# Conditioned residual stack of grouped convolutions and attention-weighted channel mixes

A Trainium2 kernel in raw Bass, and a series of changes to it. Each change is traced through the code, then its result is given.

The kernel runs 32 images through a grouped nine-tap convolution, a per-image channel matrix formed from two attention-weighted mixes, and a second grouped convolution, with biases computed from conditioning vectors. Four of the five engines run a software pipeline in which one step handles different images at different stages; the first and last steps are unrolled and the middle ones run in a hardware loop. The sync engine issues the image loads, relays and stores, the tensor engine does matmuls and transposes into the eight PSUM banks of `ps`, the scalar and vector engines evacuate banks and split values into high and low parts, and GpSimd prepares the second convolution's taps and zeroes the halos. Several SBUF buffers are doubled by image parity, and the setup work borrows buffers and banks that the pipeline uses later. Order between engines comes from explicit semaphores, whose wait values in the pipeline are mostly computed from the step index.

## The inputs

The reference program's inputs, by name, type and shape:

~~~text
x: float32 [32, 128, 2048]
cond_128: float32 [32, 128]
fside_S_0: float32 [128]
L0_cond_weight: float32 [128, 32, 9]
L0_cond_c_weight: float32 [128, 128]
L1_cond_W0: float32 [128, 128]
L1_cond_b0: float32 [128]
L1_cond_W1: float32 [128, 128]
L1_cond_b1: float32 [128]
L1_cond_W2: float32 [128, 8]
L1_cond_b2: float32 [8]
L1_cond_weight: float32 [8, 128, 128, 1]
L1_cond_bias_k: float32 [8, 128]
L2_cond_W0: float32 [128, 128]
L2_cond_b0: float32 [128]
L2_cond_W1: float32 [128, 128]
L2_cond_b1: float32 [128]
L2_cond_W2: float32 [128, 8]
L2_cond_b2: float32 [8]
L2_cond_weight: float32 [8, 128, 128, 1]
L2_cond_bias_k: float32 [8, 128]
L3_cond_weight: float32 [128, 32, 9]
L3_cond_c_weight: float32 [128, 128]
~~~

## The kernel

This version passes the check below.

~~~python
from contextlib import ExitStack
import concourse.bass as bass
from concourse import mybir
F32 = mybir.dt.float32
F32R = mybir.dt.float32r
ALU = mybir.AluOpType
ACT = mybir.ActivationFunctionType
AX = mybir.AxisListType
N, C, L = 32, 128, 2048
G = 4
GC = C // G
TAPS, PAD = 9, 4
PH = C // GC
S = L // PH
JB = 3
SLOTS = PH * JB + PH - 1
FIRST = PH - 1
K = 8
D = 128
DMA = 16
RELAY = G * DMA
ATT = 2 * K
BIAS = 2 * G + 1
def conditioned_residual_kernel(nc, x, cond, side, conv0_w, ctx0_w, mix1, mix2, conv3_w, ctx3_w, out):
    ctx = ExitStack()
    with ctx:
        def sb(name, shape, dt=F32):
            return ctx.enter_context(nc.sbuf_tensor(name, shape, dt))
        def sem(name):
            return ctx.enter_context(nc.semaphore(name))
        x_in = [sb(f"x_in{i}", [C, L]) for i in range(2)]
        x_phase = sb("x_phase", [C, PH, S])
        x_tap = sb("x_tap", [C, G, S])
        x_hi = [sb(f"x_hi{i}", [C, G, S + 2], F32R) for i in range(2)]
        x_lo = [sb(f"x_lo{i}", [C, G, S + 2], F32R) for i in range(2)]
        y_tap = sb("y_tap", [C, G, S])
        y_phase = sb("y_phase", [C, PH, S])
        y_hi = sb("y_hi", [C, PH, S], F32R)
        y_lo = sb("y_lo", [C, PH, S], F32R)
        z_phase = sb("z_phase", [C, PH, S])
        z_tap = sb("z_tap", [C, G, S])
        z_hi = [sb(f"z_hi{i}", [C, G, S + 2], F32R) for i in range(2)]
        z_lo = [sb(f"z_lo{i}", [C, G, S + 2], F32R) for i in range(2)]
        out_sb = [sb(f"out_sb{i}", [C, L]) for i in range(2)]
        taps0_hi = sb("taps0_hi", [C, JB, G, C], F32R)
        taps0_lo = sb("taps0_lo", [C, JB, G, C], F32R)
        taps3_hi = sb("taps3_hi", [C, JB, G, C], F32R)
        taps3_lo = sb("taps3_lo", [C, JB, G, C], F32R)
        mix1_w = sb("mix1_w", [C, K, C])
        mix2_wT = sb("mix2_wT", [C, K, C])
        mat1 = sb("mat1", [C, C])
        mat2T = sb("mat2T", [C, C])
        acc1 = sb("acc1", [C, C])
        acc2 = sb("acc2", [C, C])
        prod_hi = sb("prod_hi", [C, C], F32R)
        prod_lo = sb("prod_lo", [C, C], F32R)
        att_tab = sb("att_tab", [C, N, ATT])
        att_cur = [sb(f"att_cur{i}", [C, ATT]) for i in range(2)]
        agg = sb("agg", [C, 2, N])
        bias_tab = sb("bias_tab", [C, N + 2, BIAS])
        bias_cur = [sb(f"bias_cur{i}", [C, BIAS]) for i in range(2)]
        ident = sb("ident", [C, C])
        ones = sb("ones", [GC, C])
        o0, o1 = out_sb[0], out_sb[1]
        padded0 = o0[:, 0:GC * SLOTS].rearrange("o (c k) -> o c k", k=SLOTS)
        conv0_in = o0[:, 480:480 + GC * TAPS].rearrange("o (c k) -> o c k", k=TAPS)
        padded3 = o0[:, 768:768 + GC * SLOTS].rearrange("o (c k) -> o c k", k=SLOTS)
        conv3_in = o0[:, 1248:1248 + GC * TAPS].rearrange("o (c k) -> o c k", k=TAPS)
        side_rep = [o0[0:1, 1536:2048], z_phase[0:1, 3, :]]
        windows = [b[:, :, :].rearrange("c p s -> c (p s)")[:, 0:JB * PH * C]
                   .rearrange("o (j q m) -> o j q m", j=JB, q=PH) for b in (z_phase, z_tap)]
        z3 = z_tap[:, 3, :]
        ctx_in = [z3[:, 128 * l:128 * l + 128] for l in range(2)]
        condT = z3[:, 256:256 + N]
        cond_in = z3[0:N, 288:416]
        ctx_rep = [o1[:, 512 * l:512 * l + 512] for l in range(2)]
        side_in = sb("side_in", [1, C])[:, :]
        mlp_w = [[o1[:, 1024 + 256 * l + 128 * m:1152 + 256 * l + 128 * m] for m in range(2)] for l in range(2)]
        mlp_b = [[o1[:, 1536 + 2 * l + m:1537 + 2 * l + m] for m in range(2)] for l in range(2)]
        key_w = [o1[:, 1544 + K * l:1544 + K * l + K] for l in range(2)]
        key_b = [o1[0:1, 1560 + K * l:1560 + K * l + K] for l in range(2)]
        bias_k = [o1[0:K, 1576 + 128 * l:1704 + 128 * l] for l in range(2)]
        hid = [[o1[:, 1832 + 32 * (2 * l + m):1864 + 32 * (2 * l + m)] for m in range(2)] for l in range(2)]
        mixed_terms = o0[:, 0:N * K].rearrange("c (n k) -> c n k", k=K)
        mixed_sum = o0[:, 480:480 + N]
        soft = sb("soft", [N, 64])
        att_exp = [soft[:, K * l:K * l + K] for l in range(2)]
        att = [soft[:, 16 + K * l:16 + K * l + K] for l in range(2)]
        att_max = [soft[:, 32 + l:33 + l] for l in range(2)]
        att_sum = [soft[:, 34 + l:35 + l] for l in range(2)]
        att_inv = [soft[:, 36 + l:37 + l] for l in range(2)]
        attT_sb = sb("attT_sb", [K, 2, N])
        spread = sb("spread", [N, N, 2 * K])
        mix2_in = y_phase[:, :, :].rearrange("c p s -> c (p s)")[:, 0:K * C].rearrange("o (k i) -> o k i", i=C)
        ps = ctx.enter_context(nc.psum_tensor("ps", [C, 8, 512], F32))
        conv_w_in = [sem(f"conv_w_in{l}") for l in range(2)]
        ctx_w_in = [sem(f"ctx_w_in{l}") for l in range(2)]
        cond_arrived = sem("cond_arrived")
        side_arrived = sem("side_arrived")
        hidden_w_in = [sem(f"hidden_w_in{m}") for m in range(2)]
        hidden_b_in = sem("hidden_b_in")
        key_arrived = sem("key_arrived")
        bias_k_in = sem("bias_k_in")
        mix1_arrived = sem("mix1_arrived")
        mix2_arrived = sem("mix2_arrived")
        ident_step = sem("ident_step")
        padded_step = [sem(f"padded_step{l}") for l in range(2)]
        windows_cut = [sem(f"windows_cut{l}") for l in range(2)]
        windows_done = [sem(f"windows_done{l}") for l in range(2)]
        taps_hi_done = [sem(f"taps_hi_done{l}") for l in range(2)]
        taps_lo_done = [sem(f"taps_lo_done{l}") for l in range(2)]
        condT_psum = sem("condT_psum")
        condT_done = sem("condT_done")
        ctxT_psum = sem("ctxT_psum")
        ctx_rep_done = sem("ctx_rep_done")
        bias_psum = sem("bias_psum")
        bias_tab_done = sem("bias_tab_done")
        hidden_psum = sem("hidden_psum")
        hidden_done = sem("hidden_done")
        logits_psum = sem("logits_psum")
        max_done = sem("max_done")
        exp_done = sem("exp_done")
        att_step = sem("att_step")
        spread_done = sem("spread_done")
        attT_psum = sem("attT_psum")
        attT_done = sem("attT_done")
        att_tab_psum = sem("att_tab_psum")
        att_tab_done = sem("att_tab_done")
        agg_psum = sem("agg_psum")
        agg_done = sem("agg_done")
        mixed_psum = sem("mixed_psum")
        mixed_step = sem("mixed_step")
        mix2T_psum = sem("mix2T_psum")
        mix2T_done = sem("mix2T_done")
        halo_done = sem("halo_done")
        x0_halves = [sem(f"x0_half{h}") for h in range(2)]
        x0_relaid = [sem(f"x0_relaid{g}") for g in range(G)]
        x_loaded = [sem(f"x_loaded{i}") for i in range(2)]
        x_phased = sem("x_phased")
        x_relaid = sem("x_relaid")
        x_split = sem("x_split")
        conv0_done = sem("conv0_done")
        y_evac = sem("y_evac")
        y_relaid = sem("y_relaid")
        y_split = sem("y_split")
        mats_step = sem("mats_step")
        cur_done = sem("cur_done")
        prod_done = sem("prod_done")
        prod_split = sem("prod_split")
        mix_done = sem("mix_done")
        z_evac = sem("z_evac")
        z_relaid = sem("z_relaid")
        z_split = sem("z_split")
        conv3_done = sem("conv3_done")
        bias_done = sem("bias_done")
        out_evac = sem("out_evac")
        out_evac_half = sem("out_evac_half")
        out_stored = [sem(f"out_stored{i}") for i in range(2)]
        block = ctx.enter_context(nc.Block())
        def wait(eng, s, value):
            if not isinstance(value, int) or value > 0:
                eng.wait_ge(s, value)
        class Step:
            def __init__(self, half, parity):
                self.half, self.parity, self.i = half, parity, 2 * half + parity
            def has(self, d):
                return not isinstance(self.half, int) or 0 <= self.i + d < N
            def early(self, d):
                return isinstance(self.half, int) and self.i + d < FILL
            def at(self, i):
                return isinstance(self.half, int) and self.i == i
            def par(self, d):
                return (self.parity + d) % 2
            def pair(self, d):
                return self.half + (self.parity + d) // 2
        FILL = 4
        LOOP = (2, (N - 4) // 2)
        def steps(eng, one):
            for i in range(2 * LOOP[0]):
                one(Step(i // 2, i % 2) if i else first)
            with eng.Fori(LOOP[0], LOOP[1]) as half:
                one(Step(half, 0))
                one(Step(half, 1))
            for i in range(2 * LOOP[1], N + 2):
                one(Step(i // 2, i % 2))
        first = Step(0, 0)
        def window_bank(l, j):
            return (j, (4, 5, 7)[j])[l]
        def mix_banks(t):
            return (4, 5, 0, 1) if t.has(0) else (6, 7, 0, 1)
        def x_splits(b):
            return 2 * (b + G)
        @block.sync
        def _(sp):
            def count(value):
                return value if isinstance(value, int) else sp.snap(sp.to_reg(value))
            def load_x(t, d):
                b, read = count(t.i + d), count(t.i + d - 1)
                src = x[b]
                wait(sp, x_phased, read)
                sp.dma_start(x_in[t.par(d)][:, :], src).then_inc(x_loaded[t.par(d)], DMA)
            def relay_x(t, d):
                b = t.i + d
                written, read = count(b + 1), 0 if t is first and d == 0 else count(x_splits(b - 1))
                wait(sp, x_split, read)
                wait(sp, x_phased, written)
                for g in range(G):
                    sp.dma_start(x_tap[:, g, :], x_phase[GC * g:GC * g + GC, :, :])\
                      .then_inc(x0_relaid[g] if t is first and d == 0 else x_relaid, DMA)
            def relay_y(t):
                read, written = count(2 * t.i), [count(G * t.i + g + 1) for g in range(G)]
                wait(sp, y_split, read)
                for g in range(G):
                    wait(sp, y_evac, written[g])
                    sp.dma_start(y_phase[GC * g:GC * g + GC, :, :], y_tap[:, g, :]).then_inc(y_relaid, DMA)
            def relay_z(t):
                written, read = count(2 * t.i), count(2 * (t.i - 1))
                wait(sp, z_evac, written)
                wait(sp, z_split, read)
                for g in range(G):
                    sp.dma_start(z_tap[:, g, :], z_phase[GC * g:GC * g + GC, :, :]).then_inc(z_relaid, DMA)
            def store(t):
                b, written = count(t.i - 3), count(G * PH * (t.i - 2))
                dst = out[b]
                wait(sp, out_evac, written)
                if t.at(N + 1):
                    sp.wait_ge(out_evac_half, PH // 2 * G)
                sp.dma_start(dst, out_sb[t.par(-3)][:, :]).then_inc(out_stored[t.par(-3)], DMA)
            def one(t):
                if t.has(1) and t is not first:
                    relay_x(t, 1)
                if t.has(3):
                    load_x(t, 3)
                if t.has(-3):
                    store(t)
                if t.has(0):
                    relay_y(t)
                if t.has(-1):
                    relay_z(t)
            sp.dma_start(conv0_in, conv0_w).then_inc(conv_w_in[0], DMA)
            for h in range(2):
                sp.dma_start(x_in[0][:, h * L // 2:(h + 1) * L // 2], x[0, :, h * L // 2:(h + 1) * L // 2])\
                  .then_inc(x0_halves[h], DMA)
            relay_x(first, 0)
            load_x(first, 1)
            sp.dma_start(mix2_in, mix2[6].rearrange("k o i -> o k i")).then_inc(mix2_arrived, DMA)
            sp.dma_start(mix1_w[:, :, :], mix1[6].rearrange("k o i -> o k i")).then_inc(mix1_arrived, DMA)
            load_x(first, 2)
            relay_x(first, 1)
            sp.wait_ge(mix2T_psum, 2)
            steps(sp, one)
            b = N - 1
            for g in range(G):
                sp.wait_ge(out_evac, G * PH * b + PH * (g + 1))
                sp.wait_ge(out_evac_half, PH // 2 * (G + g + 1))
                sp.dma_start(out[b, GC * g:GC * g + GC, :], out_sb[b % 2][GC * g:GC * g + GC, :])\
                  .then_inc(out_stored[b % 2], DMA)
            sp.wait_ge(out_stored[0], DMA * (N // 2))
            sp.wait_ge(out_stored[1], DMA * (N // 2 - 1 + G))
        def pad_taps(eng, l, src, dst):
            eng.memset(dst, 0.0).then_inc(padded_step[l], 1)
            eng.wait_ge(conv_w_in[l], DMA)
            eng.wait_ge(padded_step[l], 1)
            eng.tensor_copy(dst[:, :, FIRST:FIRST + TAPS], src).then_inc(padded_step[l], 1)
            eng.wait_ge(ident_step, 2)
            eng.wait_ge(padded_step[l], 2)
            for g in range(G):
                r = slice(GC * g, GC * g + GC)
                eng.tensor_tensor(out=dst[r, :, FIRST + PAD], in0=dst[r, :, FIRST + PAD],
                                  in1=ident[r, GC * g:GC * g + GC], op=ALU.add).then_inc(padded_step[l], 1)
        def cut_windows(eng, l, src):
            eng.wait_ge(padded_step[l], 2 + G)
            for j in range(JB):
                for q in range(PH):
                    a = PH * (j - 1) - q + PAD + FIRST
                    eng.tensor_copy(windows[l][:, j, q, :].rearrange("o (c p) -> o c p", p=PH), src[:, :, a:a + PH])\
                       .then_inc(windows_cut[l], 1)
        @block.gpsimd
        def _(pool):
            pool.memset(ident[:, :], 0.0).then_inc(ident_step, 1)
            pool.wait_ge(ident_step, 1)
            pool.affine_select(out=ident[:, :], in_=ident[:, :], compare_op=ALU.not_equal, fill=1.0, base=0,
                               pattern=[[-1, C]], channel_multiplier=1).then_inc(ident_step, 1)
            pool.memset(ones[:, :], 1.0).then_inc(ident_step, 1)
            pool.memset(bias_tab[:, :, :], 0.0).then_inc(ident_step, 1)
            for l, m in enumerate((mix1, mix2)):
                pool.dma_start(mlp_b[l][0], m[1].rearrange("(c a) -> c a", a=1)).then_inc(hidden_b_in, DMA)
                pool.dma_start(mlp_b[l][1], m[3].rearrange("(c a) -> c a", a=1)).then_inc(hidden_b_in, DMA)
            for l, m in enumerate((mix1, mix2)):
                pool.dma_start(key_w[l], m[4]).then_inc(key_arrived, DMA)
                pool.dma_start(key_b[l], m[5].rearrange("(a k) -> a k", a=1)).then_inc(key_arrived, DMA)
            for buf in x_hi + x_lo + z_hi + z_lo:
                pool.memset(buf[:, :, 0:S + 2:S + 1].bitcast(F32), 0.0).then_inc(halo_done, 1)
            for l, m in enumerate((mix1, mix2)):
                pool.dma_start(bias_k[l], m[7]).then_inc(bias_k_in, DMA)
            pad_taps(pool, 1, conv3_in, padded3)
            cut_windows(pool, 1, padded3)
        HALOS = 8
        @block.scalar
        def _(act):
            def phase_x(t, d):
                b = t.i + d
                act.wait_ge(x_loaded[t.par(d)], DMA * (t.pair(d) + t.par(d)))
                if t is first and d == 1:
                    for g in range(G):
                        act.wait_ge(x0_relaid[g], DMA)
                else:
                    act.wait_ge(x_relaid, RELAY * (b - 1))
                act.activation(x_phase[:, :, :], x_in[t.par(d)][:, :].rearrange("c (s p) -> c p s", p=PH),
                               ACT.Copy).then_inc(x_phased, 1)
            def high_x(t, d):
                b, p = t.i + d, t.par(d)
                act.wait_ge(x_relaid, RELAY * b)
                wait(act, conv0_done, G * (b - 1))
                act.wait_ge(x_split, x_splits(b - 1))
                act.activation(x_hi[p][:, :, 1:S + 1], x_tap[:, :, :], ACT.Copy).then_inc(x_split, 1)
            def copy_bias(t):
                wait(act, y_evac, G * (t.i - 1))
                wait(act, z_evac, 2 * (t.i - 2))
                wait(act, out_evac, G * PH * (t.i - 3))
                act.activation(bias_cur[t.par(0)][:, :], bias_tab[:, t.i, :], ACT.Copy).then_inc(bias_done, 1)
            def evac_y(t, g):
                b = t.i
                if g == 0:
                    act.wait_ge(bias_done, b + 1)
                    wait(act, y_relaid, RELAY * b)
                act.wait_ge(conv0_done, G * b + g + 1)
                act.activation(y_tap[:, g, :], ps[:, g, :], ACT.Identity,
                               bias=bias_cur[t.par(0)][:, g:g + 1]).then_inc(y_evac, 1)
            def evac_z(t):
                b = t.i - 1
                act.wait_ge(bias_done, t.i + 1)
                wait(act, z_relaid, RELAY * b)
                for h in range(2):
                    act.wait_ge(mix_done, PH * b + 2 * h + 2)
                    bank = mix_banks(t)[2 * h]
                    act.activation(z_phase[:, 2 * h:2 * h + 2, :], ps[:, bank:bank + 2, :], ACT.Identity,
                                   bias=bias_cur[t.par(0)][:, 2 * G:BIAS]).then_inc(z_evac, 1)
            def evac_out(t):
                b = t.i - 2
                act.wait_ge(bias_done, t.i + 1)
                wait(act, out_stored[t.par(0)], DMA * t.pair(-2))
                o = out_sb[t.par(0)][:, :].rearrange("c (s p) -> c p s", p=PH)
                for g in range(G):
                    act.wait_ge(conv3_done, G * b + g + 1)
                    mine = PH if t.has(0) else PH // 2
                    for q in range(mine):
                        act.activation(o[GC * g:GC * g + GC, q, :], ps[GC * q:GC * q + GC, 2 + g, :], ACT.Identity,
                                       bias=bias_cur[t.par(0)][GC * q:GC * q + GC, G + g:G + g + 1])\
                           .then_inc(out_evac, PH // mine)
            def taps_high(l, j):
                hi, view = ((taps0_hi, "r g (o q) -> r g q o"), (taps3_hi, "r g (q o) -> r g q o"))[l]
                act.wait_ge(windows_done[l], j + 1)
                act.activation(hi[:, j, :, :].rearrange(view, q=PH),
                               ps[:, window_bank(l, j), :].rearrange("r (q g o) -> r g q o", q=PH, g=G), ACT.Copy)\
                   .then_inc(taps_hi_done[l], 1)
            def gelus(m):
                act.wait_ge(hidden_psum, m + 1)
                act.wait_ge(hidden_b_in, 4 * DMA)
                for l in range(2):
                    act.activation(hid[l][m], ps[:, 6, 64 + 32 * (2 * m + l):96 + 32 * (2 * m + l)], ACT.Gelu,
                                   bias=mlp_b[l][m]).then_inc(hidden_done, 1)
            def one(t):
                if t is not first:
                    if t.at(1):
                        act.wait_ge(bias_tab_done, 3)
                    copy_bias(t)
                    for g in range(G):
                        if t.has(0):
                            evac_y(t, g)
                        if g == 1 and t.early(1):
                            high_x(t, 1)
                        if g == 1 and t.has(2):
                            phase_x(t, 2)
                        if g < JB and t.at(1):
                            taps_high(1, g)
                if t.has(-1):
                    evac_z(t)
                if t.has(-2):
                    evac_out(t)
            act.dma_start(cond_in, cond).then_inc(cond_arrived, DMA)
            act.dma_start(mlp_w[0][0], mix1[0]).then_inc(hidden_w_in[0], DMA)
            act.dma_start(mlp_w[1][0], mix2[0]).then_inc(hidden_w_in[0], DMA)
            act.dma_start(mlp_w[0][1], mix1[2]).then_inc(hidden_w_in[1], DMA)
            act.dma_start(mlp_w[1][1], mix2[2]).then_inc(hidden_w_in[1], DMA)
            act.dma_start(ctx_in[0], ctx0_w).then_inc(ctx_w_in[0], DMA)
            act.dma_start(side_in, side.rearrange("(a c) -> a c", a=1)).then_inc(side_arrived, DMA)
            for j in range(JB):
                taps_high(0, j)
            act.dma_start(ctx_in[1], ctx3_w).then_inc(ctx_w_in[1], DMA)
            act.dma_start(conv3_in, conv3_w).then_inc(conv_w_in[1], DMA)
            gelus(0)
            gelus(1)
            phase_x(first, 1)
            act.wait_ge(max_done, 2)
            for l in range(2):
                act.activation(att_exp[l], ps[0:N, 6, 192 + K * l:192 + K * l + K], ACT.Exp,
                               bias=att_max[l], accum_out=att_sum[l]).then_inc(exp_done, 1)
            high_x(first, 1)
            act.wait_ge(bias_tab_done, 1)
            copy_bias(first)
            evac_y(first, 0)
            evac_y(first, 1)
            evac_y(first, 2)
            for h in range(2):
                act.wait_ge(mix2T_psum, h + 1)
                act.activation(mix2_wT[:, 4 * h:4 * h + 4, :].rearrange("i k o -> i (k o)"), ps[:, 4 + h, :],
                               ACT.Copy).then_inc(mix2T_done, 1)
            evac_y(first, 3)
            phase_x(first, 2)
            steps(act, one)
        @block.vector
        def _(dve):
            def split(done, before, hi, lo, src, high=True):
                if high:
                    dve.tensor_copy(hi, src).then_inc(done, 1)
                dve.wait_ge(done, before + 1)
                dve.tensor_tensor(out=lo, in0=src, in1=hi.bitcast(F32), op=ALU.subtract).then_inc(done, 1)
            def split_x(t, d):
                b, p = t.i + d, t.par(d)
                dve.wait_ge(x_relaid, RELAY * b)
                wait(dve, conv0_done, G * (b - 1))
                split(x_split, x_splits(b - 1), x_hi[p][:, :, 1:S + 1], x_lo[p][:, :, 1:S + 1], x_tap[:, :, :],
                      high=not t.early(d))
            def split_y(t):
                b = t.i
                dve.wait_ge(y_relaid, RELAY * (b + 1))
                wait(dve, mix_done, PH * b)
                split(y_split, 2 * b, y_hi[:, :, :], y_lo[:, :, :], y_phase[:, :, :])
            def split_z(t):
                b, p = t.i - 2, t.par(-2)
                dve.wait_ge(z_relaid, RELAY * (b + 1))
                wait(dve, conv3_done, G * (b - 1))
                split(z_split, 2 * b, z_hi[p][:, :, 1:S + 1], z_lo[p][:, :, 1:S + 1], z_tap[:, :, :])
            def mix_matrices(t):
                b, cur = t.i, att_cur[t.par(0)]
                dve.tensor_copy(cur[:, :], att_tab[:, b, :]).then_inc(cur_done, 1)
                dve.wait_ge(cur_done, b + 1)
                wait(dve, prod_done, b)
                for k in range(K):
                    for l, (w, mat, acc) in enumerate(((mix1_w, mat1, acc1), (mix2_wT, mat2T, acc2))):
                        src, dst = (acc, mat) if k % 2 else (mat, acc)
                        if k:
                            dve.wait_ge(mats_step, 2 * K * b + 2 * (k - 1) + l + 1)
                        dve.scalar_tensor_tensor(out=dst[:, :], in0=w[:, k, :], scalar=cur[:, K * l + k:K * l + k + 1],
                                                 in1=(src if k else ident)[:, :], op0=ALU.mult, op1=ALU.add)\
                           .then_inc(mats_step, 1)
            def split_product(t, d):
                b = t.i + d
                dve.wait_ge(prod_done, b + 1)
                wait(dve, mix_done, PH * b)
                split(prod_split, 2 * b, prod_hi[:, :], prod_lo[:, :], ps[:, 6, 0:C])
            def one(t):
                if t.at(1) or t.at(2):
                    split_product(t, -1)
                if t.at(1):
                    taps_low(1)
                if t.has(-2) and not t.at(N + 1):
                    split_z(t)
                if t.has(1):
                    split_x(t, 1)
                if t.has(-1) and t.has(0) and not (t.at(1) or t.at(2)):
                    split_product(t, -1)
                if t.has(0):
                    mix_matrices(t)
                    split_y(t)
                if t.at(N - 1):
                    split_product(t, 0)
                if t.at(N):
                    split_last_z()
                if not t.has(0):
                    evac_half(t)
            def taps_low(l):
                hi, lo, view = ((taps0_hi, taps0_lo, "r g (o q) -> r g q o"),
                                (taps3_hi, taps3_lo, "r g (q o) -> r g q o"))[l]
                for j in range(JB):
                    dve.wait_ge(taps_hi_done[l], j + 1)
                    dve.tensor_tensor(out=lo[:, j, :, :].rearrange(view, q=PH),
                                      in0=ps[:, window_bank(l, j), :].rearrange("r (q g o) -> r g q o", q=PH, g=G),
                                      in1=hi[:, j, :, :].rearrange(view, q=PH).bitcast(F32), op=ALU.subtract)\
                       .then_inc(taps_lo_done[l], 1)
            def bias_columns(l):
                view = "d (g o q) -> d g q o" if l == 0 else "d (g q o) -> d g q o"
                rep = ctx_rep[l].rearrange(view, g=G, q=PH)
                srep = side_rep[l].rearrange(view, g=G, q=PH)
                for q in range(PH):
                    dve.tensor_copy(rep[:, :, q, :], ps[:, 7, 128 * l:128 * l + 128].rearrange("d (g o) -> d g o", g=G))\
                       .then_inc(ctx_rep_done, 1)
                    dve.tensor_copy(srep[:, :, q, :], side_in.rearrange("d (g o) -> d g o", g=G))\
                       .then_inc(ctx_rep_done, 1)
            def bias_table(l):
                dve.tensor_copy(bias_tab[:, 2 * l:2 * l + N, G * l:G * l + G],
                                ps[:, 7, 256 + 128 * l:384 + 128 * l].rearrange("c (g n) -> c n g", g=G))\
                   .then_inc(bias_tab_done, 1)
            pad_taps(dve, 0, conv0_in, padded0)
            cut_windows(dve, 0, padded0)
            dve.wait_ge(condT_psum, 1)
            dve.tensor_copy(condT, ps[:, 6, 0:N]).then_inc(condT_done, 1)
            for h in range(2):
                dve.wait_ge(x0_halves[h], DMA)
                half = dve.tensor_copy(x_phase[:, :, h * S // 2:(h + 1) * S // 2],
                                       x_in[0][:, h * L // 2:(h + 1) * L // 2].rearrange("c (s p) -> c p s", p=PH))
            half.then_inc(x_phased, 1)
            taps_low(0)
            dve.wait_ge(logits_psum, 1)
            for l in range(2):
                dve.tensor_reduce(out=att_max[l], in_=ps[0:N, 6, 192 + K * l:192 + K * l + K], axis=AX.X, op=ALU.max,
                                  negate=True).then_inc(max_done, 1)
            dve.wait_ge(halo_done, HALOS)
            for g in range(G):
                dve.wait_ge(x0_relaid[g], DMA)
                split(x_split, 2 * g, x_hi[0][:, g, 1:S + 1], x_lo[0][:, g, 1:S + 1], x_tap[:, g, :])
            dve.wait_ge(ctxT_psum, 2)
            dve.wait_ge(side_arrived, DMA)
            bias_columns(0)
            bias_columns(1)
            for l in range(2):
                dve.wait_ge(exp_done, l + 1)
                dve.reciprocal(att_inv[l], att_sum[l]).then_inc(att_step, 1)
                dve.wait_ge(att_step, 2 * l + 1)
                dve.tensor_scalar(att[l], att_exp[l], att_inv[l], None, ALU.mult).then_inc(att_step, 1)
            dve.wait_ge(att_step, 4)
            dve.tensor_tensor(out=spread[:, :, :],
                              in0=soft[:, 16:32].rearrange("n (a k) -> n a k", a=1).to_broadcast([N, N, 2 * K]),
                              in1=ident[0:N, 0:N].rearrange("n (m a) -> n m a", a=1).to_broadcast([N, N, 2 * K]),
                              op=ALU.mult).then_inc(spread_done, 1)
            split_x(first, 1)
            dve.wait_ge(bias_psum, 1)
            dve.wait_ge(ident_step, 4)
            bias_table(0)
            bias_table(1)
            dve.wait_ge(attT_psum, 1)
            dve.tensor_copy(attT_sb[:, :, :], ps[0:K, 6, 256:320].rearrange("k (l n) -> k l n", l=2))\
               .then_inc(attT_done, 1)
            dve.wait_ge(att_tab_psum, 1)
            dve.tensor_copy(att_tab[:, :, :], ps[:, 3, :].rearrange("c (n k) -> c n k", n=N)).then_inc(att_tab_done, 1)
            dve.wait_ge(agg_psum, 1)
            dve.tensor_copy(agg[:, :, :], ps[:, 6, 320:384].rearrange("c (l n) -> c l n", l=2)).then_inc(agg_done, 1)
            dve.wait_ge(mix1_arrived, DMA)
            dve.wait_ge(mix2T_done, 2)
            dve.wait_ge(mixed_psum, 1)
            dve.wait_ge(att_tab_done, 1)
            dve.tensor_tensor(out=mixed_terms, in0=ps[:, 7, 0:N * K].rearrange("c (k n) -> c n k", k=K),
                              in1=att_tab[:, :, K:2 * K], op=ALU.mult).then_inc(mixed_step, 1)
            dve.wait_ge(mixed_step, 1)
            dve.tensor_reduce(out=mixed_sum, in_=mixed_terms, axis=AX.X, op=ALU.add).then_inc(mixed_step, 1)
            dve.wait_ge(agg_done, 1)
            for l in range(2):
                dve.wait_ge(mixed_step, 2 + l)
                dve.tensor_tensor(out=mixed_sum if l == 0 else bias_tab[:, 1:N + 1, 2 * G], in0=mixed_sum,
                                  in1=agg[:, l, :], op=ALU.add).then_inc(mixed_step if l == 0 else bias_tab_done, 1)
            mix_matrices(first)
            split_y(first)
            def evac_half(t):
                b = t.i - 2
                dve.wait_ge(bias_done, t.i + 1)
                dve.wait_ge(out_stored[t.par(0)], DMA * t.pair(-2))
                o = out_sb[t.par(0)][:, :].rearrange("c (s p) -> c p s", p=PH)
                for g in range(G):
                    dve.wait_ge(conv3_done, G * b + g + 1)
                    for q in range(PH // 2, PH):
                        dve.tensor_scalar(o[GC * g:GC * g + GC, q, :], ps[GC * q:GC * q + GC, 2 + g, :],
                                          bias_cur[t.par(0)][GC * q:GC * q + GC, G + g:G + g + 1], None, ALU.add)\
                           .then_inc(out_evac_half, 1)
            def split_last_z():
                b = N - 1
                dve.wait_ge(z_relaid, RELAY * (b + 1))
                dve.wait_ge(conv3_done, G * (b - 1))
                for g in range(G):
                    split(z_split, 2 * (b + g), z_hi[b % 2][:, g, 1:S + 1], z_lo[b % 2][:, g, 1:S + 1], z_tap[:, g, :])
            steps(dve, lambda t: None if t is first else one(t))
        @block.tensor
        def _(pe):
            def conv_tile(g, bank, hi, lo, w_hi, w_lo, done):
                n = 0
                for j in range(JB):
                    for w, a in ((w_hi, hi), (w_hi, lo), (w_lo, hi)):
                        last = pe.matmul(ps[:, bank, :], w[:, j, g, :], a[:, g, j:j + S], start=(n == 0),
                                         stop=(n == 3 * JB - 1))
                        n += 1
                last.then_inc(done, 1)
            def conv0_tile(t, g):
                b = t.i
                if t is first:
                    pe.wait_ge(x_split, 2 * (g + 1))
                elif g == 0:
                    pe.wait_ge(x_split, x_splits(b))
                    wait(pe, z_evac, 2 * (b - 1))
                if g == 2:
                    wait(pe, out_evac, G * PH * (b - 3) + 2 * PH)
                if t.at(1) or t.at(2) and g >= 2:
                    pe.wait_ge(y_evac, G * (b - 1) + g + 1)
                conv_tile(g, g, x_hi[t.par(0)], x_lo[t.par(0)], taps0_hi, taps0_lo, conv0_done)
            def mix(t):
                b = t.i - 1
                pe.wait_ge(y_split, 2 * b + 2)
                pe.wait_ge(prod_split, 2 * b + 2)
                for q in range(PH):
                    bank = mix_banks(t)[q]
                    if q == 0 and t.has(0):
                        wait(pe, out_evac, G * PH * (b - 1))
                    if q == 2 and not t.has(0):
                        pe.wait_ge(z_evac, 2 * b)
                    if q == 2 and t.has(0):
                        pe.wait_ge(y_evac, G * t.i + 2)
                    for n, (w, a) in enumerate(((prod_hi, y_hi), (prod_hi, y_lo), (prod_lo, y_hi))):
                        last = pe.matmul(ps[:, bank, :], w[:, :], a[:, q, :], start=(n == 0), stop=(n == 2))
                    last.then_inc(mix_done, 1)
            def product(t, d):
                b = t.i + d
                pe.wait_ge(mats_step, 2 * K * (b + 1))
                wait(pe, prod_split, 2 * b)
                pe.matmul(ps[:, 6, 0:C], mat1[:, :], mat2T[:, :], start=True, stop=True).then_inc(prod_done, 1)
            def conv3(t):
                b = t.i - 2
                if not t.at(N + 1):
                    pe.wait_ge(z_split, 2 * b + 2)
                for g in range(G):
                    if t.at(N + 1):
                        pe.wait_ge(z_split, 2 * (b + g + 1))
                    if g == 0 and t.has(0):
                        pe.wait_ge(y_evac, G * t.i + 4)
                    if not t.has(0):
                        pe.wait_ge(out_evac, G * PH * (b - 1) + PH * (g + 1))
                        if t.at(N + 1):
                            pe.wait_ge(out_evac_half, 2 * (g + 1))
                    if g == 2 and t.has(0):
                        pe.wait_ge(z_evac, 2 * (b + 1) + 1)
                    conv_tile(g, 2 + g, z_hi[t.par(0)], z_lo[t.par(0)], taps3_hi, taps3_lo, conv3_done)
            def one(t):
                for g in range(G):
                    if t.has(0) and t is not first:
                        conv0_tile(t, g)
                        if t.at(1) and g < JB:
                            tap_windows(1, g)
                    if g == 1 and t.has(-1) and t.has(0):
                        product(t, -1)
                if t.at(1):
                    pe.wait_ge(taps_lo_done[1], JB)
                if t.has(-1):
                    mix(t)
                if t.at(N - 1):
                    product(t, 0)
                if t.has(-2):
                    conv3(t)
            def tap_windows(l, j):
                pe.wait_ge(windows_cut[l], PH * (j + 1))
                if l == 1 and j == 0:
                    pe.wait_ge(mix2T_done, 2)
                if l == 1 and j == 2:
                    pe.wait_ge(bias_tab_done, 3)
                for q in range(PH):
                    last = pe.transpose(ps[:, window_bank(l, j), 128 * q:128 * q + 128], windows[l][:, j, q, :],
                                        ident[:, :])
                last.then_inc(windows_done[l], 1)
            def conv_biases():
                pe.wait_ge(ctx_rep_done, 4 * PH)
                for l in range(2):
                    for g in range(G):
                        o = ps[:, 7, 256 + 128 * l + N * g:256 + 128 * l + N * g + N]
                        pe.matmul(o, ctx_rep[l][:, 128 * g:128 * g + 128], condT, start=True, stop=False)
                        last = pe.matmul(o, side_rep[l][:, 128 * g:128 * g + 128], ones[0:1, 0:N], start=False,
                                         stop=True)
                last.then_inc(bias_psum, 1)
            def hidden(m):
                pe.wait_ge(hidden_w_in[m], 2 * DMA)
                if m == 0:
                    pe.wait_ge(condT_done, 1)
                else:
                    pe.wait_ge(hidden_done, 2)
                for l in range(2):
                    at = 64 + 32 * (2 * m + l)
                    last = pe.matmul(ps[:, 6, at:at + 32], mlp_w[l][m], condT if m == 0 else hid[l][0],
                                     start=True, stop=True)
                last.then_inc(hidden_psum, 1)
            def logits():
                pe.wait_ge(hidden_done, 4)
                pe.wait_ge(key_arrived, 4 * DMA)
                for l in range(2):
                    o = ps[0:N, 6, 192 + K * l:192 + K * l + K]
                    pe.matmul(o, hid[l][1], key_w[l], start=True, stop=False)
                    last = pe.matmul(o, ones[0:1, 0:N], key_b[l], start=False, stop=True)
                last.then_inc(logits_psum, 1)
            pe.wait_ge(ident_step, 3)
            pe.wait_ge(cond_arrived, DMA)
            pe.transpose(ps[:, 6, 0:N], cond_in, ident[0:N, 0:N]).then_inc(condT_psum, 1)
            for j in range(JB):
                tap_windows(0, j)
            hidden(0)
            hidden(1)
            logits()
            for l in range(2):
                pe.wait_ge(ctx_w_in[l], DMA)
                pe.transpose(ps[:, 7, 128 * l:128 * l + 128], ctx_in[l], ident[:, :]).then_inc(ctxT_psum, 1)
            pe.wait_ge(taps_lo_done[0], JB)
            conv0_tile(first, 0)
            conv_biases()
            pe.wait_ge(att_step, 4)
            for l in range(2):
                last = pe.transpose(ps[0:K, 6, 256 + N * l:256 + N * l + N], att[l], ident[0:N, 0:N])
            last.then_inc(attT_psum, 1)
            conv0_tile(first, 1)
            pe.wait_ge(spread_done, 1)
            pe.matmul(ps[:, 3, :], ones[0:N, :], spread[:, :, :].rearrange("n m k -> n (m k)"), start=True, stop=True)\
              .then_inc(att_tab_psum, 1)
            pe.wait_ge(mix2_arrived, DMA)
            for h in range(2):
                for k in range(4):
                    last = pe.transpose(ps[:, 4 + h, 128 * k:128 * k + 128], mix2_in[:, 4 * h + k, :], ident[:, :])
                last.then_inc(mix2T_psum, 1)
            conv0_tile(first, 2)
            pe.wait_ge(attT_done, 1)
            pe.wait_ge(bias_k_in, 2 * DMA)
            for l in range(2):
                last = pe.matmul(ps[:, 6, 320 + N * l:320 + N * l + N], bias_k[l], attT_sb[:, l, :], start=True, stop=True)
            last.then_inc(agg_psum, 1)
            pe.wait_ge(att_tab_done, 1)
            conv0_tile(first, 3)
            pe.wait_ge(agg_done, 1)
            pe.wait_ge(mix2T_done, 2)
            pe.wait_ge(bias_tab_done, 2)
            for k in range(K):
                last = pe.matmul(ps[:, 7, N * k:N * k + N], mix2_wT[:, k, :], agg[:, 0, :], start=True, stop=True)
            last.then_inc(mixed_psum, 1)
            steps(pe, one)
_INS = ['x', 'cond_128', 'fside_S_0', 'L0_cond_weight', 'L0_cond_c_weight',
        'L1_cond_W0', 'L1_cond_b0', 'L1_cond_W1', 'L1_cond_b1', 'L1_cond_W2', 'L1_cond_b2', 'L1_cond_weight',
        'L1_cond_bias_k', 'L2_cond_W0', 'L2_cond_b0', 'L2_cond_W1', 'L2_cond_b1', 'L2_cond_W2', 'L2_cond_b2',
        'L2_cond_weight', 'L2_cond_bias_k', 'L3_cond_weight', 'L3_cond_c_weight']
def kernel(**inputs):
    import numpy as _np
    import concourse.bacc as _bacc
    from concourse import mybir as _mybir
    from concourse.bass_utils import run_bass_kernel_spmd as _run
    nc = _bacc.Bacc("TRN2", target_bir_lowering=False, num_devices=1)
    arrays, a = {}, {}
    for name in _INS:
        v = _np.ascontiguousarray(inputs[name])
        if v.ndim == 4:
            v = v.reshape(v.shape[:3])
        arrays[f"in_{name}"] = v
        a[name] = nc.dram_tensor(f"in_{name}", v.shape, _mybir.dt.from_np(v.dtype), kind="ExternalInput").ap()
    out = nc.dram_tensor("out", (N, C, L), F32, kind="ExternalOutput").ap()
    mixes = [[a[f"L{l}_cond_{n}"] for n in ("W0", "b0", "W1", "b1", "W2", "b2", "weight", "bias_k")] for l in (1, 2)]
    conditioned_residual_kernel(nc, a['x'], a['cond_128'], a['fside_S_0'], a['L0_cond_weight'], a['L0_cond_c_weight'],
                                mixes[0], mixes[1], a['L3_cond_weight'], a['L3_cond_c_weight'], out)
    r = _run(nc, [arrays], core_ids=[0])
    return r.results[0]["out"]
~~~

## The check

Each version is built for the chip and then run in the instruction-level simulator with its race detector on. The run must end, and the outputs must be finite and agree with the reference within bounds. A version can fail by a data race (a PSUM bank conflict among them), a semaphore race, a deadlock, NaN or inf, wrong values, a read of memory that it has not written, or a refusal by the build. The simulator fills memory that was never written with NaN and refuses most reads of bytes that still belong to an earlier tile.

## Change 1, to the kernel above

~~~diff
--- before.py
+++ after.py
@@ -508,12 +508,13 @@
                                   negate=True).then_inc(max_done, 1)
             dve.wait_ge(halo_done, HALOS)
             for g in range(G):
-                dve.wait_ge(x0_relaid[g], DMA)
+                dve.wait_ge(x_relaid, RELAY)
                 split(x_split, 2 * g, x_hi[0][:, g, 1:S + 1], x_lo[0][:, g, 1:S + 1], x_tap[:, g, :])
-            dve.wait_ge(ctxT_psum, 2)
-            dve.wait_ge(side_arrived, DMA)
-            bias_columns(0)
-            bias_columns(1)
+                if g == 0:
+                    dve.wait_ge(ctxT_psum, 2)
+                    dve.wait_ge(side_arrived, DMA)
+                    bias_columns(0)
+                    bias_columns(1)
             for l in range(2):
                 dve.wait_ge(exp_done, l + 1)
                 dve.reciprocal(att_inv[l], att_sum[l]).then_inc(att_step, 1)
@@ -524,7 +525,6 @@
                               in0=soft[:, 16:32].rearrange("n (a k) -> n a k", a=1).to_broadcast([N, N, 2 * K]),
                               in1=ident[0:N, 0:N].rearrange("n (m a) -> n m a", a=1).to_broadcast([N, N, 2 * K]),
                               op=ALU.mult).then_inc(spread_done, 1)
-            split_x(first, 1)
             dve.wait_ge(bias_psum, 1)
             dve.wait_ge(ident_step, 4)
             bias_table(0)
@@ -538,6 +538,7 @@
             dve.tensor_copy(agg[:, :, :], ps[:, 6, 320:384].rearrange("c (l n) -> c l n", l=2)).then_inc(agg_done, 1)
             dve.wait_ge(mix1_arrived, DMA)
             dve.wait_ge(mix2T_done, 2)
+            split_x(first, 1)
             dve.wait_ge(mixed_psum, 1)
             dve.wait_ge(att_tab_done, 1)
             dve.tensor_tensor(out=mixed_terms, in0=ps[:, 7, 0:N * K].rearrange("c (k n) -> c n k", k=K),
~~~

The change makes the vector engine's first four splits wait on `x_relaid` instead of `x0_relaid[g]`, moves the `bias_columns` calls inside that loop after the first split, and moves `split_x(first, 1)` after the `mix2T_done` wait. Two things are to be checked: whether `x_relaid` can reach `RELAY` without the `x_split` increments that follow the wait, and whether nothing ahead of the moved `split_x(first, 1)` depends on it.

`x_relaid` is raised only in `relay_x`, whose target is `x0_relaid[g] if t is first and d == 0 else x_relaid`. The relay of image 0 therefore leaves `x_relaid` at 0. Its first 64 come from `relay_x(first, 1)`, which begins with `wait(sp, x_split, read)`, where `read` is `x_splits(0)` = 2 * (0 + 4) = 8. Those eight counts come only from the four `split` calls in this loop, two each. `high_x(first, 1)` adds the ninth and itself waits for `x_relaid` 64 and `x_split` 8.

At g = 0 the vector engine stops at `dve.wait_ge(x_relaid, RELAY)` with both semaphores at 0. The sync engine waits for `x_split` 8 before it issues the relay that would raise `x_relaid`. Each waits for the other, and the tensor engine waits in `conv0_tile(first, 0)` for `x_split` 2.

The moved `split_x(first, 1)` supplies count 10. That value is first waited for in step 1 of the sync, scalar and tensor engines, while the setup work outside this call needs at most 8, so nothing ahead of the call depends on it. It is never reached: the kernel deadlocks.

Verdict: it deadlocks.

Result: the version deadlocked.

~~~text
DeadlockException: Deadlock detected!
simulate(): machine quiescent with 44 timeline(s) still parked — deadlock:
  core 0 I-1113: parked on SemWait { wait: SyncWait { sync_type: semaphore, id: 157, ant_name: Some("x_relaid"), wait_mode: sem_ge_imm, wait_value: Some(64), wait_reg: None }, receive_overhead_ns: 7 }
  core 0 I-1115: parked on DeviceAcquire { device: Engine { engine: DVE, component: WAIT_STAGE }, role: OTHER, parts: DeviceParts { mask: 65535, mode: 0 } }
  core 0 I-1117: parked on DeviceAcquire { device: Engine { engine: DVE, component: WAIT_STAGE }, role: OTHER, parts: DeviceParts { mask: 65535, mode: 0 } }
  core 0 I-1910: parked on DeviceAcquire { device: Engine { engine: PE, component: WAIT_STAGE }, role: OTHER, parts: DeviceParts { mask: 65535, mode: 0 } }
[cut]
~~~

## Change 2, to the kernel above

~~~diff
--- before.py
+++ after.py
@@ -599,8 +599,6 @@
                     bank = mix_banks(t)[q]
                     if q == 0 and t.has(0):
                         wait(pe, out_evac, G * PH * (b - 1))
-                    if q == 2 and not t.has(0):
-                        pe.wait_ge(z_evac, 2 * b)
                     if q == 2 and t.has(0):
                         pe.wait_ge(y_evac, G * t.i + 2)
                     for n, (w, a) in enumerate(((prod_hi, y_hi), (prod_hi, y_lo), (prod_lo, y_hi))):
~~~

The change removes from `mix` the tensor engine's wait on `z_evac` before the third product at the step where `t.has(0)` is false. Two things are to be checked: whether other waits order that step's writes to banks 0 and 1 of `ps` after `evac_z` has read the previous image there, and whether `conv3` at that step still writes banks 4 and 5 after `evac_z` has read them.

At step 32 `mix` handles image 31 in banks (6, 7, 0, 1). Banks 0 and 1 last held image 30's third and fourth products, which `evac_z` reads at h = 1 of step 31; that read takes `z_evac` to 62. In steps 2 to 31 `conv0_tile` waits for `z_evac` before its first write to bank 0, but step 32 has no `conv0_tile`. Its `mix` still waits for `y_split` 64 and `prod_split` 64. The work behind those reaches the scalar engine no later than `evac_y` of step 31, issued ahead of `evac_z`. `conv3` at step 31 waits for `z_evac` at 2 * (29 + 1) + 1 = 61, the first half alone.

Banks 4 and 5 were read by that first half. `conv3` of step 31 waited for 61 before writing them, and `evac_z` at step 32 reads banks 6, 7, 0 and 1, so that place holds.

At q = 2 the tensor engine therefore writes bank 0 with nothing ordering it after the scalar engine's read. The Trainium skill, on its page "PSUM — Partial Sum Buffer", says that two engines in one bank and quadrant at once collide. The version has a data race on bank 0.

Verdict: it fails with a data race.

Result: the version failed with a data race.

~~~text
PsumBankConflict: PSUM bank conflict (core 0): PE WRITE(ps) and the earlier Activation READ(ps) both use PSUM bank 0, partitions 0-31, and nothing orders them: the earlier instruction is Activation instruction #743 and engine PE is only synchronized with Activation instructions through #742. Two engines may not access one 2048-byte PSUM bank within the same 32-partition quadrant at the same time, reads included and whether or not their bytes overlap (here partitions 0-127 on Activation and 0-127 on PE): the bank is one single-ported RAM per partition and the hardware does not arbitrate. On trn2 the NEFF runs to completion and NRT reports TRAINIUM_NC_ERROR_TYPE_PSUM_COLLISION (NRT_EXEC_COMPLETED_WITH_ERR, code 1004), a colliding read can return corrupted data and a colliding Activation or DVE write is mostly dropped; measured for every pairing of a PE write, an Activation read or write and a DVE read or write in one block, clean across quadrants and across banks. Order the two with a semaphore wait, or put them on different banks. (neuron-cc's scheduler fences such pairs, in a pass concourse does not run; Tile serializes the accesses to each PSUM bank.)
[cut]
~~~

## Change 3, to the kernel above

~~~diff
--- before.py
+++ after.py
@@ -400,6 +400,7 @@
             act.wait_ge(bias_tab_done, 1)
             copy_bias(first)
             evac_y(first, 0)
+            high_x(first, 1)
             evac_y(first, 1)
             evac_y(first, 2)
             for h in range(2):
@@ -599,8 +600,6 @@
                     bank = mix_banks(t)[q]
                     if q == 0 and t.has(0):
                         wait(pe, out_evac, G * PH * (b - 1))
-                    if q == 2 and not t.has(0):
-                        pe.wait_ge(z_evac, 2 * b)
                     if q == 2 and t.has(0):
                         pe.wait_ge(y_evac, G * t.i + 2)
                     for n, (w, a) in enumerate(((prod_hi, y_hi), (prod_hi, y_lo), (prod_lo, y_hi))):
~~~

The change adds a `high_x(first, 1)` call on the scalar engine after `evac_y(first, 0)` and removes the `z_evac` wait from `mix` where `t.has(0)` is false. Two things are to be checked: whether `x_split` counts and accesses to `x_hi[1]` stay ordered with every `high_x(first, 1)` call, and whether the last `mix` writes banks 0 and 1 only after `evac_z` has read them.

Image 0 leaves `x_split` at 8; the first `high_x(first, 1)` makes it 9 and the subtract of `split_x(first, 1)` makes it 10. The second call follows the scalar engine's wait for `bias_tab_done` 1, which is met by `bias_table(0)`, behind that subtract on the vector engine. The tensor engine reads `x_hi[1]` only after `mix2T_done` 2, raised behind the second call. Accesses to `x_hi[1]` stay ordered, but `x_split` is now 11.

For image 2, `high_x` at step 1 makes it 12. The vector engine gets to the subtract into `x_lo[0]` only after `taps_low(1)`, whose wait for `taps_hi_done[1]` 3 lies behind that `high_x`. At step 2 `conv0_tile` waits for `x_splits(2)` = 12, a value `high_x` alone now reaches. The tensor engine's waits on `prod_split` 2 and `taps_lo_done[1]` cover only work ahead of the subtract. The tile's second matmul reads `x_lo[0]` unordered against that write: a data race.

The removed `z_evac` wait is a second fault. Step 32's `mix` writes banks 0 and 1 having waited only for 61, while the second read of `evac_z` makes 62. It lies thirty steps later, so `x_lo[0]` is met first.

Verdict: it fails with a data race.

Result: the version failed with a data race.

~~~text
RaceCondition: Single-core race (core 0)
READ(x_lo0) without proper synchronization with prior op WRITE(x_lo0) which is DVE instruction #90, but this READ is only synchronized with DVE instructions through #89.
Prior Instruction I-1233 : DVE TensorTensor wait:S[x_split]>=11 out=[dt.float32r@x_lo0_set+1:[[2056, 128], [514, 4], [1, 512]]] in=[dt.float32@x_tap_set:[[2048, 128], [1, 2048]], dt.float32@x_hi0_set+1:[[2056, 128], [514, 4], [1, 512]]] op=AluOpType.subtract  update:S[x_split]++1
Current Instruction I-2078 :  PE Matmult out=[dt.float32@ps_set:[[4096, 128], [1, 512]]] in=[dt.float32r@x_lo0_set:[[2056, 128], [1, 512]], dt.float32r@taps0_hi_set:[[1536, 128], [1, 128]]] start_tensor_calc=False stop_tensor_calc=False tile_size=(128, 128) tile_position=(0, 0) 
~~~
